# A change to a kernel

A Trainium2 kernel in raw Bass. Each change is traced through the code before it is run; then its result is given, and at the end why.

## The kernel

This version passes the check below.

~~~python
from contextlib import ExitStack
import concourse.bass as bass
from concourse import mybir
F32 = mybir.dt.float32
F32R = mybir.dt.float32r
F16 = mybir.dt.float16
I32 = mybir.dt.int32
ALU = mybir.AluOpType
ACT = mybir.ActivationFunctionType
P = 128
def dlrm_tower(nc, dense, ids, tables, W_top1, b_top1, W_top2, b_top2, W_top3, out):
    B, D = dense.shape
    T = len(tables)
    F = T + 1
    NT = B // P
    N1, N2 = W_top1.shape[1], W_top2.shape[1]
    C1, C2 = N1 // P, N2 // P
    M = F - 1
    PAIRS = F * (F - 1) // 2
    ZC = 3
    ZP = PAIRS // ZC
    GS = 16
    NG = P // GS
    TC = 8
    TV = 6
    small = [f for f in range(T) if tables[f].shape[0] <= TC * P and tables[f].shape[0] % TC == 0]
    TR = tables[small[0]].shape[0] // TC
    small = [f for f in small if tables[f].shape[0] == TR * TC][:6]
    K = len(small)
    small_slot = [T - 1 - f for f in small]
    turned = [r for r in range(1, F) if r not in small_slot] + [0]
    groups = [turned[n:n + 4] for n in range(0, len(turned), 4)]
    NX = len(groups)
    XD, XA = NX - NX // 2, NX // 2
    dense_group = next(g for g in range(NX) if F - 1 in groups[g])
    assert D == P and ZP * ZC == PAIRS and ZP <= P and GS * M <= 512 and N1 <= 512 and NT % 2 == 0
    assert K % 2 == 0 and K <= 6 and TR * TC <= 2048 and B <= 512 and 0 not in small_slot and dense_group % 2 == 0
    def runs(group):
        found = []
        for k, r in enumerate(group):
            if found and r == found[-1][0] + found[-1][2]:
                found[-1][2] += 1
            else:
                found.append([r, k, 1])
        return found
    def pair_start(f):
        return f * (F - 1) - f * (f - 1) // 2
    with ExitStack() as ctx:
        def sb(name, shape, dt=F32):
            return ctx.enter_context(nc.sbuf_tensor(name, shape, dt))
        def ps(name):
            return ctx.enter_context(nc.psum_tensor(name, [P, 512], F32))
        def sem(name):
            return ctx.enter_context(nc.semaphore(name))
        ident = sb("ident", [P, P])
        anti = sb("anti", [M, M])
        row_of = sb("row_of", [TR, TC])
        ids_sb = sb("ids_sb", [P, NT, T], I32)
        ids_f = sb("ids_f", [P, NT, K])
        ids_t = sb("ids_t", [K, B], F16)
        pick = sb("pick", [K, K, TR], F16)
        ids_wide = sb("ids_wide", [TR, K * B])
        table = sb("table", [TR, 2, TC * D])
        table_hi = sb("table_hi", [TR, 2, TC * D], F32R)
        table_lo = sb("table_lo", [TR, 2, TC * D], F32R)
        distance = sb("distance", [TR, 2, B])
        hot = sb("hot", [TR, 2, TC, B], F32R)
        small_rows = sb("small_rows", [D, K * B])
        rows = sb("rows", [P, 2, F, D])
        xt = sb("xt", [D, P, F])
        gram = sb("gram", [M, P, M])
        z = sb("z", [P, PAIRS])
        zt = sb("zt", [ZP, ZC, P])
        dense_t = sb("dense_t", [D, P])
        h1 = sb("h1", [P, C1, P])
        h2 = sb("h2", [P, C2, P])
        w1_first = sb("w1_first", [D, N1])
        w1_last = sb("w1_last", [D, N1])
        w1_dense = sb("w1_dense", [D, N1])
        w1_pairs = sb("w1_pairs", [ZP, ZC, N1])
        w2 = sb("w2", [P, C1, N2])
        w3 = sb("w3", [P, C2])
        b1 = sb("b1", [P, C1])
        b2 = sb("b2", [P, C2])
        y = sb("y", [1, B])
        x_bank = [ps("x_bank0"), ps("x_bank1")]
        g_bank = [ps("g_bank0"), ps("g_bank1")]
        z_bank = ps("z_bank")
        h_bank = [ps("h_bank0"), ps("h_bank1")]
        y_bank = ps("y_bank")
        spread_bank = [z_bank, y_bank, *h_bank, *x_bank]
        def h1_out(c):
            return h_bank[c % 2][:, c // 2 * P:c // 2 * P + P]
        h2_out = [h_bank[0][:, 3 * P:4 * P], z_bank[:, ZC * P:ZC * P + P]]
        assert C2 == 2 and C1 == 4 and ZC == 3
        ids_loaded = sem("ids_loaded")
        consts_cleared = sem("consts_cleared")
        consts_ready = sem("consts_ready")
        ids_float = sem("ids_float")
        ids_turned = sem("ids_turned")
        ids_t_ready = sem("ids_t_ready")
        ids_spread = sem("ids_spread")
        ids_wide_ready = sem("ids_wide_ready")
        table_loaded = [sem("table_loaded0"), sem("table_loaded1")]
        act_warm = sem("act_warm")
        hi_ready = sem("hi_ready")
        lo_ready = sem("lo_ready")
        distance_ready = sem("distance_ready")
        hot_ready_v = sem("hot_ready_v")
        hot_ready_s = sem("hot_ready_s")
        small_summed = sem("small_summed")
        small_copied = sem("small_copied")
        gathered = [[sem(f"gathered{p}_{g}") for g in range(NX)] for p in range(2)]
        dense_loaded = [sem("dense_loaded0"), sem("dense_loaded1")]
        w1_loaded = sem("w1_loaded")
        w1_dense_ready = sem("w1_dense_ready")
        weights_loaded = sem("weights_loaded")
        x_turned = sem("x_turned")
        x_ready = [sem("x_ready_v"), sem("x_ready_s")]
        small_placed = [sem("small_placed_v"), sem("small_placed_s")]
        dense_ready = sem("dense_ready")
        g_summed = sem("g_summed")
        g_copied = [sem("g_copied_v"), sem("g_copied_s")]
        z_turned = sem("z_turned")
        z_copied = sem("z_copied")
        zt_turned = sem("zt_turned")
        zt_copied = sem("zt_copied")
        h1_summed = [sem("h1_summed0"), sem("h1_summed1")]
        h1_ready = [sem("h1_ready_v"), sem("h1_ready_s")]
        h2_summed = [sem("h2_summed0"), sem("h2_summed1")]
        h2_ready = [sem("h2_ready_v"), sem("h2_ready_s")]
        y_summed = sem("y_summed")
        y_ready = sem("y_ready")
        y_stored = sem("y_stored")
        block = ctx.enter_context(nc.Block())
        @block.sync
        def _(sp):
            def load_table(i):
                sp.dma_start(table[:, i % 2, :], tables[small[i]].rearrange("(p c) d -> p (c d)", c=TC),
                             ).then_inc(table_loaded[i % 2], 16)
            def load_dense(t):
                sp.dma_start(rows[:, t % 2, F - 1, :], dense[t * P:t * P + P, :]).then_inc(dense_loaded[t % 2], 16)
            sp.dma_start(ids_sb[:], ids.rearrange("(t p) f -> p t f", p=P)).then_inc(ids_loaded, 16)
            load_table(0)
            load_table(1)
            load_dense(0)
            load_dense(1)
            sp.dma_start(w1_first[:], W_top1[0:D, :]).then_inc(w1_loaded, 16)
            sp.dma_start(w1_last[:], W_top1[D + PAIRS:D + PAIRS + D, :]).then_inc(w1_loaded, 16)
            for i in range(2, K):
                sp.wait_ge(hi_ready, i - 1)
                sp.wait_ge(lo_ready, i - 1)
                load_table(i)
                if i == 2:
                    sp.dma_start(w1_pairs[:], W_top1[D:D + PAIRS, :].rearrange("(c p) n -> p c n", c=ZC),
                                 ).then_inc(weights_loaded, 16)
                    sp.dma_start(w2[:], W_top2.rearrange("(c p) n -> p c n", c=C1)).then_inc(weights_loaded, 16)
                    with nc.allow_non_contiguous_dma(reason="columns of a few hundred words, once"):
                        sp.dma_start(b1[:], b_top1.rearrange("(c p) -> p c", c=C1)).then_inc(weights_loaded, 16)
                        sp.dma_start(b2[:], b_top2.rearrange("(c p) -> p c", c=C2)).then_inc(weights_loaded, 16)
                        sp.dma_start(w3[:], W_top3.rearrange("(c p) o -> p (c o)", c=C2),
                                     ).then_inc(weights_loaded, 16)
            for t in range(2, NT):
                sp.wait_ge(x_turned, NX * (t - 1))
                load_dense(t)
            sp.wait_ge(y_ready, 1)
            sp.dma_start(out.rearrange("n o -> o n"), y[:]).then_inc(y_stored, 16)
            sp.wait_ge(y_stored, 16)
        @block.gpsimd
        def _(pool):
            nc.gpsimd.memset(ident[:], 0.0).then_inc(consts_cleared, 1)
            nc.gpsimd.memset(anti[:], 0.0).then_inc(consts_cleared, 1)
            pool.wait_ge(consts_cleared, 2)
            nc.gpsimd.affine_select(out=ident[:], in_=ident[:], compare_op=ALU.not_equal, fill=1.0, base=0,
                                    pattern=[[-1, P]], channel_multiplier=1).then_inc(consts_ready, 1)
            nc.gpsimd.affine_select(out=anti[:], in_=anti[:], compare_op=ALU.not_equal, fill=1.0,
                                    base=-(M - 1), pattern=[[1, M]], channel_multiplier=1).then_inc(consts_ready, 1)
            nc.gpsimd.iota(row_of[:], pattern=[[1, TC]], base=0, channel_multiplier=TC,
                           allow_small_or_imprecise_dtypes=True).then_inc(consts_ready, 1)
            pool.wait_ge(ids_loaded, 16)
            for t in range(NT):
                if t >= 2:
                    pool.wait_ge(x_turned, NX * (t - 1))
                for g in range(NX):
                    for r in groups[g]:
                        if r < T:
                            pool.indirect_dma_start(
                                rows[:, t % 2, r, :], None, tables[T - 1 - r],
                                bass.IndirectOffsetOnAxis(ids_sb[:, t, T - 1 - r:T - r], 0),
                            ).then_inc(gathered[t % 2][g], 16)
        @block.tensor
        def _(pe):
            def spread_ids():
                pe.wait_ge(consts_ready, 3)
                pe.wait_ge(ids_float, 1)
                for t in range(NT):
                    mm = pe.transpose(x_bank[0][0:K, t * P:t * P + P], ids_f[:, t, :], ident[:])
                mm.then_inc(ids_turned, 1)
                pe.wait_ge(ids_t_ready, 1)
                for i in range(K):
                    pe.matmul(spread_bank[i][0:TR, 0:B], pick[:, i, :], ids_t[:], start=True,
                              stop=True).then_inc(ids_spread, 1)
            def look_up(i, q):
                pe.wait_ge(hi_ready, i + 1)
                if not isinstance(i, int) or i >= 2:
                    pe.wait_ge(small_copied, i - 1)
                for c in range(TC):
                    if c < TV:
                        pe.wait_ge(hot_ready_v, TV * i + c + 1)
                    else:
                        pe.wait_ge(hot_ready_s, (TC - TV) * i + c - TV + 1)
                    pe.matmul(g_bank[q][:, 0:B], table_hi[:, q, c * D:c * D + D], hot[:, q, c, :],
                              start=(c == 0), stop=False)
                pe.wait_ge(lo_ready, i + 1)
                for c in range(TC):
                    mm = pe.matmul(g_bank[q][:, 0:B], table_lo[:, q, c * D:c * D + D], hot[:, q, c, :],
                                   start=False, stop=(c == TC - 1))
                mm.then_inc(small_summed, 1)
            def turn_group(p, i, g):
                t = 2 * i + p
                n = sum(r < T for r in groups[g])
                pe.wait_ge(gathered[p][g], 16 * n * i + 16 * n)
                if g == dense_group:
                    pe.wait_ge(dense_loaded[p], 16 * i + 16)
                if g >= 2:
                    pe.wait_ge(x_ready[g % 2], (XD, XA)[g % 2] * t + g // 2)
                for k, r in enumerate(groups[g]):
                    mm = pe.transpose(x_bank[g % 2][:, k * P:k * P + P], rows[:, p, r, :], ident[:])
                mm.then_inc(x_turned, 1)
            def interact(p, i):
                t = 2 * i + p
                pe.wait_ge(small_placed[0], t + 1)
                pe.wait_ge(small_placed[1], t + 1)
                pe.wait_ge(x_ready[1], XA * t + XA)
                pe.wait_ge(x_ready[0], XD * t + XD)
                for g in range(NG):
                    if g >= 2:
                        pe.wait_ge(g_copied[g % 2], NG // 2 * t + g // 2)
                    for k in range(GS):
                        s = GS * g + k
                        mm = pe.matmul(g_bank[g % 2][0:M, k * M:k * M + M], xt[:, s, 0:M], xt[:, s, 1:F],
                                       start=True, stop=True)
                    mm.then_inc(g_summed, 1)
            def layer1_dense(p, i):
                t = 2 * i + p
                pe.wait_ge(dense_ready, t + 1)
                for c in range(C1):
                    if c == C1 - 1:
                        pe.wait_ge(g_copied[0], NG // 2 * t + NG // 2)
                        pe.wait_ge(g_copied[1], NG // 2 * t + NG // 2)
                    pe.matmul(h1_out(c), w1_dense[:, c * P:c * P + P], dense_t[:], start=(c < 2), stop=False,
                              skip_group_check=True)
            def pairs(p, i):
                for f in range(F - 1):
                    n = F - 1 - f
                    at = pair_start(f)
                    mm = pe.transpose(z_bank[:, at:at + n], gram[0:n, :, F - 2 - f], anti[0:n, M - n:M])
                mm.then_inc(z_turned, 1)
            def turn_pairs(p, i):
                t = 2 * i + p
                pe.wait_ge(z_copied, t + 1)
                for c in range(ZC):
                    mm = pe.transpose(z_bank[0:ZP, c * P:c * P + P], z[:, c * ZP:c * ZP + ZP], ident[:])
                mm.then_inc(zt_turned, 1)
            def layer1_pairs(p, i):
                t = 2 * i + p
                pe.wait_ge(zt_copied, t + 1)
                for bank in range(2):
                    for c in range(bank, C1, 2):
                        for k in range(ZC):
                            mm = pe.matmul(h1_out(c), w1_pairs[:, k, c * P:c * P + P], zt[:, k, :],
                                           start=False, stop=(k == ZC - 1), skip_group_check=True)
                    mm.then_inc(h1_summed[bank], 1)
            def layer2(p, i):
                t = 2 * i + p
                for half in range(2):
                    pe.wait_ge(h1_ready[half], t + 1)
                    for c in range(C2):
                        for k in range(half, C1, 2):
                            mm = pe.matmul(h2_out[c], w2[:, k, c * P:c * P + P], h1[:, k, :],
                                           start=(k == 0), stop=(k == C1 - 1))
                        if half == 1:
                            mm.then_inc(h2_summed[c], 1)
            def layer3(p, i):
                t = 2 * i + p
                pe.wait_ge(h2_ready[0], t + 1)
                pe.wait_ge(h2_ready[1], t + 1)
                for c in range(C2):
                    mm = pe.matmul(y_bank[0:1, bass.ts(t, P)], w3[:, c:c + 1], h2[:, c, :],
                                   start=(c == 0), stop=(c == C2 - 1))
                mm.then_inc(y_summed, 1)
            def finish_tile(p, i, between):
                layer1_dense(p, i)
                pairs(p, i)
                for step, gs in ((turn_pairs, (0,)), (layer1_pairs, (1,)), (layer2, (2,)), (layer3, (3,))):
                    if between:
                        for g in gs:
                            turn_group(1 - p, i, g)
                    step(p, i)
                if between:
                    for g in range(4, NX):
                        turn_group(1 - p, i, g)
            spread_ids()
            for i in range(2):
                look_up(i, i)
            with nc.tensor.Fori(1, K // 2) as u:
                for q in range(2):
                    look_up(2 * u + q, q)
            pe.wait_ge(ids_wide_ready, K)
            pe.wait_ge(small_copied, K)
            pe.wait_ge(w1_dense_ready, 1)
            pe.wait_ge(weights_loaded, 80)
            with nc.tensor.Fori(0, NT // 2) as i:
                for g in range(NX):
                    turn_group(0, i, g)
                interact(0, i)
                finish_tile(0, i, True)
                interact(1, i)
                finish_tile(1, i, False)
        def copy_group(eng_copy, g):
            for r, k, n in runs(groups[g]):
                op = eng_copy(
                    xt[:, :, r:r + n].rearrange("d s r -> d r s"),
                    x_bank[g % 2][:, k * P:(k + n) * P].rearrange("d (r s) -> d r s", r=n),
                )
            return op
        @block.vector
        def _(dve):
            dve.wait_ge(consts_ready, 3)
            for n in range(K):
                nc.vector.tensor_copy(pick[:, n, :], ident[0:K, n:n + 1].to_broadcast([K, TR]))
            dve.wait_ge(ids_loaded, 16)
            for f, n, m in runs(small):
                op = nc.vector.tensor_copy(ids_f[:, :, n:n + m], ids_sb[:, :, f:f + m])
            op.then_inc(ids_float, 1)
            dve.wait_ge(ids_turned, 1)
            nc.vector.tensor_copy(ids_t[:], x_bank[0][0:K, 0:B]).then_inc(ids_t_ready, 1)
            def split_and_mark(i, q):
                if not isinstance(i, int) or i >= 2:
                    dve.wait_ge(small_summed, i - 1)
                dve.wait_ge(ids_wide_ready, i + 1)
                for c in range(TV):
                    nc.vector.tensor_scalar(hot[:, q, c, :], ids_wide[:, bass.ts(i, B)], row_of[:, c:c + 1], None,
                                            ALU.is_equal).then_inc(hot_ready_v, 1)
                dve.wait_ge(hi_ready, i + 1)
                nc.vector.tensor_tensor(table_lo[:, q, :], table[:, q, :], table_hi[:, q, :].bitcast(F32),
                                        ALU.subtract).then_inc(lo_ready, 1)
            for i in range(2):
                split_and_mark(i, i)
            with nc.vector.Fori(1, K // 2) as u:
                for q in range(2):
                    split_and_mark(2 * u + q, q)
            dve.wait_ge(w1_loaded, 32)
            nc.vector.tensor_tensor(w1_dense[:], w1_first[:], w1_last[:], ALU.add).then_inc(w1_dense_ready, 1)
            dve.wait_ge(small_copied, K)
            dve.wait_ge(weights_loaded, 80)
            def place(t, g):
                dve.wait_ge(x_turned, NX * t + g + 1)
                copy_group(nc.vector.tensor_copy, g).then_inc(x_ready[0], 1)
                if g == 0:
                    for n in range(0, K, 2):
                        op = nc.vector.tensor_copy(xt[:, :, small_slot[n]], small_rows[:, bass.ds(n * B + P * t, P)])
                    op.then_inc(small_placed[0], 1)
            def keep_products(t):
                for g in range(0, NG, 2):
                    dve.wait_ge(g_summed, NG * t + g + 1)
                    nc.vector.tensor_copy(gram[:, GS * g:GS * g + GS, :],
                                          g_bank[0][0:M, 0:GS * M].rearrange("r (s f) -> r s f", f=M),
                                          ).then_inc(g_copied[0], 1)
            def finish_tile(t, between):
                dve.wait_ge(z_turned, t + 1)
                nc.vector.tensor_copy(z[:], z_bank[:, 0:PAIRS]).then_inc(z_copied, 1)
                if between:
                    place(t + 1, 0)
                dve.wait_ge(h1_summed[0], t + 1)
                for c in range(0, C1, 2):
                    op = nc.vector.tensor_scalar(h1[:, c, :], h1_out(c), b1[:, c:c + 1], 0.0, ALU.add, ALU.max)
                op.then_inc(h1_ready[0], 1)
                if between:
                    place(t + 1, 2)
                dve.wait_ge(h2_summed[0], t + 1)
                nc.vector.tensor_scalar(h2[:, 0, :], h2_out[0], b2[:, 0:1], 0.0, ALU.add,
                                        ALU.max).then_inc(h2_ready[0], 1)
                if between:
                    for g in range(4, NX, 2):
                        place(t + 1, g)
            with nc.vector.Fori(0, NT // 2) as i:
                for g in range(0, NX, 2):
                    place(2 * i, g)
                keep_products(2 * i)
                finish_tile(2 * i, True)
                keep_products(2 * i + 1)
                finish_tile(2 * i + 1, False)
            dve.wait_ge(y_summed, NT)
            nc.vector.tensor_copy(y[:], y_bank[0:1, 0:B]).then_inc(y_ready, 1)
        @block.scalar
        def _(act):
            def widen_and_split(i, q):
                act.wait_ge(table_loaded[q], 16 * (i // 2) + 16 if isinstance(i, int) else 8 * i - 8 * q + 16)
                if not isinstance(i, int) or i >= 2:
                    act.wait_ge(small_summed, i - 1)
                nc.scalar.copy(table_hi[:, q, :], table[:, q, :]).then_inc(hi_ready, 1)
                act.wait_ge(ids_wide_ready, i + 1)
                for c in range(TV, TC):
                    nc.scalar.activation(distance[:, c % 2, :], ids_wide[:, bass.ts(i, B)], ACT.Abs,
                                         bias=row_of[:, c:c + 1], scale=-1.0).then_inc(distance_ready, 1)
                    act.wait_ge(distance_ready, (TC - TV) * i + c - TV + 1)
                    nc.scalar.activation(hot[:, q, c, :], distance[:, c % 2, :], ACT.Relu, bias=1.0,
                                         scale=-1.0).then_inc(hot_ready_s, 1)
            def copy_small(i, q):
                act.wait_ge(small_summed, i + 1)
                nc.scalar.copy(small_rows[:, bass.ts(i, B)], g_bank[q][:, 0:B]).then_inc(small_copied, 1)
            def widen(i):
                act.wait_ge(ids_spread, i + 1)
                nc.scalar.copy(ids_wide[:, i * B:i * B + B], spread_bank[i][0:TR, 0:B]).then_inc(ids_wide_ready, 1)
            act.wait_ge(consts_ready, 3)
            nc.scalar.activation(distance[:, 0, 0:TC], row_of[:], ACT.Abs).then_inc(act_warm, 1)
            act.wait_ge(act_warm, 1)
            widen(0)
            widen_and_split(0, 0)
            widen(1)
            widen_and_split(1, 1)
            copy_small(0, 0)
            for i in range(2, K):
                widen(i)
            with nc.scalar.Fori(1, K // 2) as u:
                for q in range(2):
                    widen_and_split(2 * u + q, q)
                    copy_small(2 * u + q - 1, 1 - q)
            copy_small(K - 1, 1)
            act.wait_ge(weights_loaded, 80)
            def place(t, g):
                act.wait_ge(x_turned, NX * t + g + 1)
                copy_group(nc.scalar.copy, g).then_inc(x_ready[1], 1)
                if g == 1:
                    for n in range(1, K, 2):
                        op = nc.scalar.copy(xt[:, :, small_slot[n]], small_rows[:, bass.ds(n * B + P * t, P)])
                    op.then_inc(small_placed[1], 1)
            def keep_products(t):
                act.wait_ge(x_ready[0], XD * t + dense_group // 2 + 1)
                nc.scalar.copy(dense_t[:], xt[:, :, F - 1]).then_inc(dense_ready, 1)
                for g in range(1, NG, 2):
                    act.wait_ge(g_summed, NG * t + g + 1)
                    nc.scalar.copy(gram[:, GS * g:GS * g + GS, :],
                                   g_bank[1][0:M, 0:GS * M].rearrange("r (s f) -> r s f", f=M),
                                   ).then_inc(g_copied[1], 1)
            def finish_tile(t, between):
                act.wait_ge(zt_turned, t + 1)
                nc.scalar.copy(zt[:], z_bank[0:ZP, 0:ZC * P].rearrange("r (c s) -> r c s", c=ZC)).then_inc(zt_copied, 1)
                if between:
                    place(t + 1, 1)
                act.wait_ge(h1_summed[1], t + 1)
                for c in range(1, C1, 2):
                    op = nc.scalar.activation(h1[:, c, :], h1_out(c), ACT.Relu, bias=b1[:, c:c + 1])
                op.then_inc(h1_ready[1], 1)
                act.wait_ge(h2_summed[1], t + 1)
                nc.scalar.activation(h2[:, 1, :], h2_out[1], ACT.Relu, bias=b2[:, 1:2]).then_inc(h2_ready[1], 1)
                if between:
                    for g in range(3, NX, 2):
                        place(t + 1, g)
            with nc.scalar.Fori(0, NT // 2) as i:
                for g in range(1, NX, 2):
                    place(2 * i, g)
                keep_products(2 * i)
                finish_tile(2 * i, True)
                keep_products(2 * i + 1)
                finish_tile(2 * i + 1, False)
def kernel(**inputs):
    import numpy as np
    import concourse.bacc as bacc
    from concourse import mybir as _mybir
    from concourse.bass_utils import run_bass_kernel_spmd
    nc = bacc.Bacc("TRN2", target_bir_lowering=False, num_devices=1)
    arrays, args = {}, {}
    for name, value in inputs.items():
        a = np.ascontiguousarray(value)
        arrays[f"in_{name}"] = a
        args[name] = nc.dram_tensor(f"in_{name}", a.shape, _mybir.dt.from_np(a.dtype), kind="ExternalInput").ap()
    samples = inputs["r_dense_features"].shape[0]
    out = nc.dram_tensor("out_y", (samples, 1), _mybir.dt.float32, kind="ExternalOutput").ap()
    tables = [args[f"tbl_{f}"] for f in range(inputs["ids"].shape[1])]
    dlrm_tower(nc, args["r_dense_features"], args["ids"], tables, args["W_top1"], args["b_top1"],
               args["W_top2"], args["b_top2"], args["W_top3"], out)
    r = run_bass_kernel_spmd(nc, [arrays], core_ids=[0])
    return r.results[0]["out_y"]
~~~

## The check

Each version is built for the chip and then run in the instruction-level simulator with its race detector on. The run must end, and the outputs must be finite and agree with the reference within bounds. A version can fail by a data race, a semaphore race, a deadlock, NaN or inf, wrong values, a read of memory that it has not written, or a refusal by the build. The simulator fills memory that was never written with NaN and refuses most reads of bytes that still belong to an earlier tile. The race detector takes semaphore waits and drains, with what follows from them, as order. Queue order serves between TensorE's matmuls and transposes, except in the row-tile case below; on another engine it does not order a compute instruction's write after an earlier compute instruction's read, whatever the distance. It also counts as data races, when nothing orders them, two engines on one PSUM bank and 32-partition quadrant, reads included; two matmuls from different row tiles of one tiling mode into one bank and quadrant; and two Pool instructions in which different Q7 cores both read or both write the same 16 partitions, the cores being counted from each operand's start partition. A wait on an engine's compute instruction covers its earlier compute instructions. Most reads of SBUF or PSUM bytes last written under another tensor's name are refused, padding included.

## Change 1, to the kernel above

~~~diff
--- before.py
+++ after.py
@@ -35,6 +35,7 @@
     dense_group = next(g for g in range(NX) if F - 1 in groups[g])
     assert D == P and ZP * ZC == PAIRS and ZP <= P and GS * M <= 512 and N1 <= 512 and NT % 2 == 0
     assert K % 2 == 0 and K <= 6 and TR * TC <= 2048 and B <= 512 and 0 not in small_slot and dense_group % 2 == 0
+    first_groups = [[], [0], [1], [2], [3], [4, 5]]
     def runs(group):
         found = []
         for k, r in enumerate(group):
@@ -202,7 +203,7 @@
                               stop=True).then_inc(ids_spread, 1)
             def look_up(i, q):
                 pe.wait_ge(hi_ready, i + 1)
-                if not isinstance(i, int) or i >= 2:
+                if i >= 2:
                     pe.wait_ge(small_copied, i - 1)
                 for c in range(TC):
                     if c < TV:
@@ -295,28 +296,25 @@
                 for step, gs in ((turn_pairs, (0,)), (layer1_pairs, (1,)), (layer2, (2,)), (layer3, (3,))):
                     if between:
                         for g in gs:
-                            turn_group(1 - p, i, g)
+                            turn_group(1 - p, i + p, g)
                     step(p, i)
                 if between:
                     for g in range(4, NX):
-                        turn_group(1 - p, i, g)
+                        turn_group(1 - p, i + p, g)
             spread_ids()
-            for i in range(2):
-                look_up(i, i)
-            with nc.tensor.Fori(1, K // 2) as u:
-                for q in range(2):
-                    look_up(2 * u + q, q)
-            pe.wait_ge(ids_wide_ready, K)
+            for i in range(K):
+                look_up(i, i % 2)
+                if i == 1:
+                    pe.wait_ge(ids_wide_ready, K)
+                for g in first_groups[i]:
+                    turn_group(0, 0, g)
             pe.wait_ge(small_copied, K)
-            pe.wait_ge(w1_dense_ready, 1)
-            pe.wait_ge(weights_loaded, 80)
-            with nc.tensor.Fori(0, NT // 2) as i:
-                for g in range(NX):
-                    turn_group(0, i, g)
-                interact(0, i)
-                finish_tile(0, i, True)
-                interact(1, i)
-                finish_tile(1, i, False)
+            for t in range(NT):
+                interact(t % 2, t // 2)
+                if t == 0:
+                    pe.wait_ge(w1_dense_ready, 1)
+                    pe.wait_ge(weights_loaded, 80)
+                finish_tile(t % 2, t // 2, t + 1 < NT)
         def copy_group(eng_copy, g):
             for r, k, n in runs(groups[g]):
                 op = eng_copy(
@@ -336,7 +334,7 @@
             dve.wait_ge(ids_turned, 1)
             nc.vector.tensor_copy(ids_t[:], x_bank[0][0:K, 0:B]).then_inc(ids_t_ready, 1)
             def split_and_mark(i, q):
-                if not isinstance(i, int) or i >= 2:
+                if i >= 2:
                     dve.wait_ge(small_summed, i - 1)
                 dve.wait_ge(ids_wide_ready, i + 1)
                 for c in range(TV):
@@ -345,22 +343,16 @@
                 dve.wait_ge(hi_ready, i + 1)
                 nc.vector.tensor_tensor(table_lo[:, q, :], table[:, q, :], table_hi[:, q, :].bitcast(F32),
                                         ALU.subtract).then_inc(lo_ready, 1)
-            for i in range(2):
-                split_and_mark(i, i)
-            with nc.vector.Fori(1, K // 2) as u:
-                for q in range(2):
-                    split_and_mark(2 * u + q, q)
-            dve.wait_ge(w1_loaded, 32)
-            nc.vector.tensor_tensor(w1_dense[:], w1_first[:], w1_last[:], ALU.add).then_inc(w1_dense_ready, 1)
-            dve.wait_ge(small_copied, K)
-            dve.wait_ge(weights_loaded, 80)
             def place(t, g):
                 dve.wait_ge(x_turned, NX * t + g + 1)
                 copy_group(nc.vector.tensor_copy, g).then_inc(x_ready[0], 1)
-                if g == 0:
-                    for n in range(0, K, 2):
-                        op = nc.vector.tensor_copy(xt[:, :, small_slot[n]], small_rows[:, bass.ds(n * B + P * t, P)])
-                    op.then_inc(small_placed[0], 1)
+                if g == 0 and t > 0:
+                    place_small(t)
+            def place_small(t):
+                dve.wait_ge(small_copied, K)
+                for n in range(0, K, 2):
+                    op = nc.vector.tensor_copy(xt[:, :, small_slot[n]], small_rows[:, n * B + P * t:n * B + P * t + P])
+                op.then_inc(small_placed[0], 1)
             def keep_products(t):
                 for g in range(0, NG, 2):
                     dve.wait_ge(g_summed, NG * t + g + 1)
@@ -384,20 +376,28 @@
                 if between:
                     for g in range(4, NX, 2):
                         place(t + 1, g)
-            with nc.vector.Fori(0, NT // 2) as i:
-                for g in range(0, NX, 2):
-                    place(2 * i, g)
-                keep_products(2 * i)
-                finish_tile(2 * i, True)
-                keep_products(2 * i + 1)
-                finish_tile(2 * i + 1, False)
+            for i in range(K):
+                split_and_mark(i, i % 2)
+                for g in first_groups[i - 1] if i else []:
+                    if g % 2 == 0:
+                        place(0, g)
+            for g in first_groups[K - 1]:
+                if g % 2 == 0:
+                    place(0, g)
+            place_small(0)
+            dve.wait_ge(w1_loaded, 32)
+            nc.vector.tensor_tensor(w1_dense[:], w1_first[:], w1_last[:], ALU.add).then_inc(w1_dense_ready, 1)
+            dve.wait_ge(weights_loaded, 80)
+            for t in range(NT):
+                keep_products(t)
+                finish_tile(t, t + 1 < NT)
             dve.wait_ge(y_summed, NT)
             nc.vector.tensor_copy(y[:], y_bank[0:1, 0:B]).then_inc(y_ready, 1)
         @block.scalar
         def _(act):
             def widen_and_split(i, q):
-                act.wait_ge(table_loaded[q], 16 * (i // 2) + 16 if isinstance(i, int) else 8 * i - 8 * q + 16)
-                if not isinstance(i, int) or i >= 2:
+                act.wait_ge(table_loaded[q], 16 * (i // 2) + 16)
+                if i >= 2:
                     act.wait_ge(small_summed, i - 1)
                 nc.scalar.copy(table_hi[:, q, :], table[:, q, :]).then_inc(hi_ready, 1)
                 act.wait_ge(ids_wide_ready, i + 1)
@@ -423,19 +423,16 @@
             copy_small(0, 0)
             for i in range(2, K):
                 widen(i)
-            with nc.scalar.Fori(1, K // 2) as u:
-                for q in range(2):
-                    widen_and_split(2 * u + q, q)
-                    copy_small(2 * u + q - 1, 1 - q)
-            copy_small(K - 1, 1)
-            act.wait_ge(weights_loaded, 80)
             def place(t, g):
                 act.wait_ge(x_turned, NX * t + g + 1)
                 copy_group(nc.scalar.copy, g).then_inc(x_ready[1], 1)
-                if g == 1:
-                    for n in range(1, K, 2):
-                        op = nc.scalar.copy(xt[:, :, small_slot[n]], small_rows[:, bass.ds(n * B + P * t, P)])
-                    op.then_inc(small_placed[1], 1)
+                if g == 1 and t > 0:
+                    place_small(t)
+            def place_small(t):
+                act.wait_ge(small_copied, K)
+                for n in range(1, K, 2):
+                    op = nc.scalar.copy(xt[:, :, small_slot[n]], small_rows[:, n * B + P * t:n * B + P * t + P])
+                op.then_inc(small_placed[1], 1)
             def keep_products(t):
                 act.wait_ge(x_ready[0], XD * t + dense_group // 2 + 1)
                 nc.scalar.copy(dense_t[:], xt[:, :, F - 1]).then_inc(dense_ready, 1)
@@ -458,13 +455,18 @@
                 if between:
                     for g in range(3, NX, 2):
                         place(t + 1, g)
-            with nc.scalar.Fori(0, NT // 2) as i:
-                for g in range(1, NX, 2):
-                    place(2 * i, g)
-                keep_products(2 * i)
-                finish_tile(2 * i, True)
-                keep_products(2 * i + 1)
-                finish_tile(2 * i + 1, False)
+            for i in range(2, K + 1):
+                if i < K:
+                    widen_and_split(i, i % 2)
+                copy_small(i - 1, 1 - i % 2)
+                for g in first_groups[i - 1]:
+                    if g % 2:
+                        place(0, g)
+            place_small(0)
+            act.wait_ge(weights_loaded, 80)
+            for t in range(NT):
+                keep_products(t)
+                finish_tile(t, t + 1 < NT)
 def kernel(**inputs):
     import numpy as np
     import concourse.bacc as bacc
~~~

### Trace

1. The diff in order.
 - `first_groups` is a new Python list, indexed 0 to 5.
 - PE `look_up`: `small_copied` wait conditioned on `i >= 2`.
 - PE `finish_tile`: the turned tile becomes `(1 - p, i + p)`; touches x_bank, rows, gathered, dense_loaded.
 - PE main: lookups unrolled, tile 0's turns placed between them; `ids_wide_ready` wait after lookup 1; w1 and weight waits after the first `interact`.
 - DVE: splits unrolled, `place(0, g)` between them; `place_small` separate for tile 0; w1_dense sum later; tile loop unrolled.
 - ACT: integer table wait, splits, copies and places interleaved, same `place_small`, tile loop unrolled.

2. Shapes. The input sizes are not printed. A list of six entries fits K = 6, and groups 0 to 5 fit NX = 6. With F = 27, PAIRS = 351 = 3*117 and `turned` has 21 entries: NX = 6, XD = XA = 3. F - 1 = 26 is the twentieth entry, so it is in group 4, which is even as asserted; group 5 is slot 0 alone. These values agree with every assert. B is 256 or 512.

3. Does a turn overwrite x_bank while spread ids are being read? `spread_bank[4]` and `[5]` are x_bank0 and x_bank1. PE does lookup 0, lookup 1, `pe.wait_ge(ids_wide_ready, K)`, then turn 0. Six ACT copies are finished by then, which also frees z, y and h banks. DVE's read into `ids_t` is covered by `ids_t_ready`. Can that wait hang? ACT reaches `widen(2)` after `copy_small(0, 0)`, which needs small_summed 1 from lookup 0. Lookup 1 needs hi 2 and hot values of table 1, all made before `copy_small(0, 0)`. No cycle.

4. First trips across the queues. PE: L0, L1, turn0, L2, turn1, L3, turn2, L4, turn3, L5, turn4, turn5. DVE: S0, S1, S2, place0, S3, S4, place2, S5, place4. ACT after the widens: W2, copy1, W3, copy2, place1, W4, copy3, W5, copy4, place3, copy5, place5.
 - L2 needs hi 3, `small_copied` 1, hot from S2 and W2. S2 and W2 need small_summed 1. Satisfied.
 - place0 needs x_turned 1 from turn0, ahead of L2.
 - turn2 needs x_ready_v 1 from place0, which precedes S3, and S3 was already needed by L3.
 - place1 needs x_turned 2, given by turn1 after L2; W4 follows it and is needed by L4.
 - turn3 needs x_ready_s 1 from place1. turn4 needs x_ready_v 2: place2 requires x_turned 3, given before L4.
 - turn5 needs x_ready_s 2: place3 waits for x_turned 4, given after L4, and copy4 for small_summed 5. Both are ahead of turn5.
 - `copy_small(5, 1)` needs L5 only. The startup ends.

5. Are small-table banks selected correctly? For ACT i = 2, 3, 6, `1 - i % 2` gives 1, 0, 1 for copies 1, 2, 5: parity matches `g_bank[q]`. L_i waits `small_copied >= i - 1`, so the copy of i-2 from the same bank is done. The table wait is 16, 32, 48 per parity; SP's next load into a slot waits for hi and lo. No competing increment can meet it.

6. Could ACT's `distance` write overtake an old read? Writing half 0 for table i+1 follows the wait on table i's c = 7 distance, issued after the c = 6 Relu. Writing half 1 follows the next c = 6 wait, issued after the c = 7 Relu. Both reads are covered.

7. Tile 0's small slots. `place_small(0)` on each engine waits `small_copied` 6, an ACT self-wait included, so small_rows is complete. PE `interact` waits for small_placed 1 on both, x_ready 3 on both. ACT may now read `xt[:, :, F - 1]` for dense_t while DVE writes small slots: the slots are different elements of xt. Small_rows was written under its own name. Calls for t > 0 give increments 2 onward, matching `t + 1`.

8. g_bank at `interact(0)`: PE waits `small_copied` K first, so the last ACT reads are over. DVE waits for w1 and weights before keeping products; SP issues those after hi 1 and lo 1, and nothing in them depends on PE's interact. PE waits for w1_dense after interact, but its g = 2 wait on g_copied needs DVE, which has produced w1_dense by then. That is order, not a cycle.

9. Tile crossing from odd to even, newly overlapped. For p = 1, i = 0, the turn is `turn_group(0, 1, g)`: t = 2, gathered wait 16n*2, dense_loaded 32. Pool and SP began tile 2 after x_turned 6, so the parity-0 waits of tile 0 were already met. Could rows be replaced too soon? x_turned 6 covers all tile 0 transposes. For t = 3 the gate is 12; it needs tile 1's turns only. With NT = 4, `t + 1 < NT` is false at t = 3 on all three engines; with NT = 2 at t = 1.

10. Could `place(2, 0)` overwrite xt still read by tile 1? It waits x_turned 13, an increment after PE's interact(1) matmuls; the Trainium skill's PSUM page says matmuls start and complete in program order. The x_bank was freed since interact(1) waited x_ready 6 on both engines. For group 4, ACT's dense_t read of tile 1 is closed by `dense_ready`, which layer1_dense waited for before any turn.

11. Remaining reuse across t to t+1. dense_t: ACT waits h1_summed[1], after layer1_dense. gram: its next writes wait on g_summed of t+1, after pairs(t). z_bank and h_bank0 hold h2 outputs until h2_ready, waited by layer3 before the next layer1. h1 and h2 writes wait on sums behind their readers. zt and z follow PE's counts likewise.

12. Steady-state wait cycle at odd tiles? PE: turn0, z_copied, turn1, zt_copied, turn2, h1_ready, turn3, h2_ready, turn4, turn5. DVE: z, place0, h1, place2, h2, place4. ACT: zt, place1, h1, h2, place3, place5. turn3 needs only place1; turn5 needs place3, which needs turn3 and h2_summed, both earlier on PE. Every wait points backwards.

13. Operands: slices are now integer forms of the same shapes, engines unchanged, no allocation added. PSUM accumulation in g_bank is not broken by transposes, since those go to x_bank.

14. Weighing: no fault was found. The riskiest new access is turn 0 into x_bank0 amid the lookups, closed by `pe.wait_ge(ids_wide_ready, K)`; the odd-tile overlap is closed by x_turned and x_ready counts. The forecast is a pass, the residual risk being the unprinted sizes.

Verdict before the run: it passes the check (chance of passing: 92 in 100).

### Result

The version passed the check.

## Why change 1 passed

A near version failed with a data race:

~~~text
RaceCondition: Single-core race (core 0)
READ(small_rows) without proper synchronization with prior op WRITE(small_rows) which is Activation instruction #46, but this READ is only synchronized with Activation instructions through #45.
Prior Instruction I-1731 : ACT TensorCopy wait:S[small_summed]>=6 out=[dt.float32@small_rows_set+2560:[[3072, 128], [1, 512]]] in=[dt.float32@g_bank1_set:[[512, 128], [1, 512]]]  update:S[small_copied]++1
Current Instruction I-1736 : ACT TensorCopy out=[dt.float32@xt_set+5:[[3456, 128], [27, 128]]] in=[dt.float32@small_rows_set+2560:[[3072, 128], [1, 128]]]  update:S[small_placed_s]++1
~~~

From that version to this one:

~~~diff
--- before.py
+++ after.py
@@ -430,4 +430,5 @@
                     place_small(t)
             def place_small(t):
+                act.wait_ge(small_copied, K)
                 for n in range(1, K, 2):
                     op = nc.scalar.copy(xt[:, :, small_slot[n]], small_rows[:, n * B + P * t:n * B + P * t + P])
~~~

The weak place is ACT's `place_small(0)`, which reads `small_rows` soon after ACT's own `copy_small(5, 1)` writes its last 512 columns. In the passing kernel before the change, PE held tile 0's turns behind `pe.wait_ge(small_copied, K)`, so ACT's `x_turned` wait in `place` carried that order. Change 1 moves the turns ahead of that PE wait. Group 5's turn waits only for the gathers and `x_ready[1]` at 2, so `x_turned` at 6 says nothing of the last small copy.

The near version lacks `act.wait_ge(small_copied, K)`. Its message names the pair: I-1731 writes from `small_rows_set+2560` (5 * 512) and makes the `small_copied` increment; I-1736 reads 128 columns there. The reader is synchronized through Activation #45 but not #46. Number 45 is likely the last copy of `place(0, 3)`, reached through group 5's turn.

The added wait needs all six increments of `small_copied`, so it covers that write. DVE has the same wait in its own `place_small`.

The deciding rule comes from the check's text and the message: ACT queue order alone does not order this read after the write. The Trainium skill's VectorE page measures stale same-engine reads, including a ScalarE accumulator output used as the next `scale`; this pair on the chip was not run.

The trace in hindsight. The forecast was right. Step 7 decided it: it cites "an ACT self-wait included, so small_rows is complete". It does not say that moving the turns is what made that wait necessary.

Step 14 names "turn 0 into x_bank0 amid the lookups" as the riskiest access; the near run shows the read of `small_rows` to be a proven one.

Step 12 is false in "turn3 needs only place1": `turn_group` also waits for `gathered[p][g]`. Those gathers wait at most for earlier `x_turned` counts, so no cycle follows.

Step 8 is false in saying that SP issues the w1 and weight loads after hi 1 and lo 1: that holds for the five `weights_loaded` transfers, while `w1_first` and `w1_last` are issued before SP's loop, with no wait. Nothing in either depends on `interact`, so the conclusion stands.

Step 3 is loose in saying that the hot values of table 1 are all made before `copy_small(0, 0)`: DVE makes six of the eight on its own queue, unordered with that copy, and lookup 1 also waits for `lo_ready` at 2. Neither needs a small copy, so no cycle follows there either.

Step 2 left "B is 256 or 512"; the message settles 512, hence NT = 4, and its 27 and 3072 confirm F = 27 and K = 6. The pass settles the deadlock questions for the simulator.

To carry over. When work is moved ahead of a wait on one engine, list the reads and writes on other engines that relied on that wait through a later semaphore, including a read of data the reading ACT queue wrote itself, and check that each is still ordered by a wait or an explicit drain, or by what follows from them.
